# A change to a kernel

A Trainium2 kernel in Tile for eight cores. Each change is traced through the code before it is run; then its result is given, and at the end why.

## The inputs

From the reference program:

~~~python
kernel_name = 'mk_xattn_ffn_d1_seqx_r8_9e6e47'
~~~

The reference program's inputs, by name, type and shape, before any split over the cores:

~~~text
x: bfloat16 [16, 128, 256]
fside_S2_0: bfloat16 [128]
ctx_2048: bfloat16 [16, 128, 256]
L0_xattn_k: bfloat16 [16, 256]
L0_ffn_Wg: bfloat16 [16, 256]
L0_ffn_W1: bfloat16 [16, 176, 256]
L0_ffn_W3: bfloat16 [16, 176, 256]
L0_ffn_W2: bfloat16 [16, 256, 176]
L0_ffn_Ws1: bfloat16 [352, 256]
L0_ffn_Ws3: bfloat16 [352, 256]
L0_ffn_Ws2: bfloat16 [256, 352]
~~~

## The kernel

This version passes the check below. Lines that stand in the diff are not repeated here, as marked.

~~~python
# ... lines 1 to 5 stand in the diff
    get_dma_mask_from_physical,
    logical_to_physical_core_id,
)
AX = ("core_a", "core_b", "hbm")
BF = mybir.dt.bfloat16
F32 = mybir.dt.float32
ALU = mybir.AluOpType
# ... lines 13 to 18 stand in the diff
        "ctx_2048": (None, AX, None),
        "fside_S2_0": (AX,),
        "L0_xattn_k": (AX, None),
    }
def kernel(tc, ins, outs):
    nc = tc.nc
# ... lines 25 to 114 stand in the diff
            fill=1.0, base=0, channel_multiplier=1,
        )
        G.memset(J[:], 0.0)
        G.affine_select(
# ... lines 119 to 357 stand in the diff
~~~

## The check

Each version is built for the chip and then run in the instruction-level simulator with its race detector on. The run must end, and the outputs must be finite and agree with the reference within bounds. A version can fail by a data race, a semaphore race, a deadlock, NaN or inf, wrong values, a read of memory that it has not written, or a refusal by the build. The simulator fills memory that was never written with NaN and refuses most reads of bytes that still belong to an earlier tile. Tile gives a tile its slot at its first write; tiles of one tag take their slots in the order in which the code first writes them, while other ready work may be reordered; a deadlock over slots is found when the kernel is built.

## Change 1, to the kernel above

~~~diff
--- before.py
+++ after.py
@@ -1,5 +1,4 @@
 import concourse.bass as bass
-import concourse.tile as tile
 from concourse import mybir
 from concourse.libnrt import (
     PhysicalAddress,
@@ -13,6 +12,7 @@
 ACTF = mybir.ActivationFunctionType
 X = mybir.AxisListType.X
 GROUPS = [list(range(8))]
+NK = 22
 def input_shard_spec():
     return {
         "x": (None, AX, None),
@@ -25,90 +25,90 @@
     out = outs[0]
     V, S, G, PE, SP = nc.vector, nc.scalar, nc.gpsimd, nc.tensor, nc.sync
     x, ctx = ins["x"], ins["ctx_2048"]
-    kpad = nc.dram_tensor("kpad", [2, 512], BF)
-    gath = nc.dram_tensor("gath", [16, 128, 256], BF)
+    kpad = nc.dram_tensor("kpad", [512], BF)
+    gath = [nc.dram_tensor(f"gath{o}", [16, 8, 8, 256], BF) for o in range(2)]
+    pid = SP.partition_id()
     with tc.sbuf_pool(name="w", bufs=1) as wp, tc.sbuf_pool(
         name="s", bufs=2
-    ) as sp, tc.psum_pool(name="ps", bufs=1) as pp:
+    ) as sp, tc.psum_pool(name="ps", bufs=1) as pp, tc.manual_schedule():
+        HH = [1, 0]
+        dum = wp.tile([128, 512], BF, name="dum")
+        V.memset(dum[:], 0.0)
         xt = wp.tile([128, 2, 256], BF, name="xt")
         ct = wp.tile([128, 2, 256], BF, name="ct")
         skip = wp.tile([128, 2], BF, name="skip")
         Hk = wp.tile([128, 2, 256], BF, name="Hk")
-        z = wp.tile([2, 128], BF, name="z")
-        V.memset(z[:], 0.0)
-        for hh in range(2):
-            SP.dma_start(
-                out=xt[:, hh, :],
-                in_=x[:, 8 * hh : 8 * hh + 8, :].rearrange("b j d -> j b d"),
-            )
-        S.dma_start(out=kpad[:, 128:384], in_=ins["L0_xattn_k"][:, :])
-        S.dma_start(out=kpad[:, 0:128], in_=z[:])
-        for hh in range(2):
-            SP.dma_start(
-                out=ct[:, hh, :],
-                in_=ctx[:, 8 * hh : 8 * hh + 8, :].rearrange("b j d -> j b d"),
-            )
-        fs = ins["fside_S2_0"][:]
-        with nc.allow_non_contiguous_dma(reason="256 skip values"):
-            for hh in range(2):
-                G.dma_start(
-                    out=skip[:, hh : hh + 1],
-                    in_=bass.AP(
-                        tensor=fs.tensor, offset=8 * hh, ap=[[1, 8], [0, 16], [1, 1]]
-                    ),
-                )
-        kp = kpad[:, :]
-        S.dma_start(
-            out=Hk[:],
-            in_=bass.AP(tensor=kp.tensor, offset=1, ap=[[1, 128], [512, 2], [1, 256]]),
-        )
-        NI = 2816
+        def tok(src, o):
+            h = HH[o]
+            return src[:, 8 * h : 8 * h + 8, :].rearrange("b j d -> j b d")
+        SP.dma_start(out=xt[:, 0, :], in_=tok(x, 0))
+        S.dma_start(out=ct[:, 0, :], in_=tok(ctx, 0))
+        SP.dma_start(out=xt[:, 1, :], in_=tok(x, 1))
+        S.dma_start(out=ct[:, 1, :], in_=tok(ctx, 1))
+        kin = ins["L0_xattn_k"][:, :]
+        SP.dma_start(
+            out=Hk[:, 0, :],
+            in_=bass.AP(tensor=kin.tensor, offset=129, ap=[[1, 128], [1, 256]]),
+        )
+        SP.dma_start(
+            out=kpad[:].rearrange("(r c) -> r c", r=2),
+            in_=bass.AP(tensor=kin.tensor, offset=0, ap=[[0, 2], [1, 256]]),
+        )
         WgT = wp.tile([128, 2, 16], BF, name="WgT")
         Ws1T = wp.tile([128, 2, 352], BF, name="Ws1T")
         Ws3T = wp.tile([128, 2, 352], BF, name="Ws3T")
-        W1T = [wp.tile([128, 2, 704], BF, name=f"W1T{q}") for q in range(4)]
-        W3T = [wp.tile([128, 2, 704], BF, name=f"W3T{q}") for q in range(4)]
-        W2n = wp.tile([128, 2, NI], BF, name="W2n")
-        W2T = wp.tile([128, 22, 2, 128], BF, name="W2T")
+        KP = [(0, 4), (4, 10), (10, 16), (16, 22)]
+        W1T = [wp.tile([128, b - a, 2, 128], BF, name=f"W1T{a}") for a, b in KP]
+        W3T = [wp.tile([128, b - a, 2, 128], BF, name=f"W3T{a}") for a, b in KP]
+        W2n = wp.tile([128, 16, 2, 8, NK], BF, name="W2n")
+        W2p = wp.tile([128, 2, NK, 16, 8], BF, name="W2p")
+        W2T = wp.tile([128, NK, 2, 128], BF, name="W2T")
         Ws2n = wp.tile([128, 2, 384], BF, name="Ws2n")
         Ws2T = wp.tile([128, 3, 2, 128], BF, name="Ws2T")
-        w1 = ins["L0_ffn_W1"].rearrange("e i d -> (e i) d")
-        w3 = ins["L0_ffn_W3"].rearrange("e i d -> (e i) d")
-        w2 = ins["L0_ffn_W2"]
-        SP.dma_start_transpose(out=WgT[:], in_=ins["L0_ffn_Wg"][:, :])
+        V.memset(Ws2n[:, :, 352:384], 0.0)
+        w1 = ins["L0_ffn_W1"].rearrange("e (s k) d -> (e s) (k d)", k=NK)
+        w3 = ins["L0_ffn_W3"].rearrange("e (s k) d -> (e s) (k d)", k=NK)
         SP.dma_start_transpose(out=Ws1T[:], in_=ins["L0_ffn_Ws1"][:, :])
         SP.dma_start_transpose(out=Ws3T[:], in_=ins["L0_ffn_Ws3"][:, :])
-        V.memset(Ws2n[:, :, 352:384], 0.0)
-        def ld13(q):
-            SP.dma_start_transpose(out=W1T[q][:], in_=w1[q * 704 : (q + 1) * 704, :])
-            SP.dma_start_transpose(out=W3T[q][:], in_=w3[q * 704 : (q + 1) * 704, :])
-        ld13(0)
         SP.dma_start(
-            out=W2n[:].rearrange("p t (e i) -> p t e i", e=16),
-            in_=w2.rearrange("e (p t) i -> p t e i", t=2),
+            out=Hk[:, 1, :],
+            in_=bass.AP(tensor=kpad[:].tensor, offset=129, ap=[[1, 128], [1, 256]]),
+        )
+        SP.dma_start_transpose(out=WgT[:], in_=ins["L0_ffn_Wg"][:, :])
+        SP.dma_start(
+            out=W2n[:].rearrange("p e t s k -> p e (t s k)"),
+            in_=ins["L0_ffn_W2"].rearrange("e (p t) i -> p e (t i)", t=2),
         )
         SP.dma_start(
             out=Ws2n[:, :, 0:352],
             in_=ins["L0_ffn_Ws2"].rearrange("(p t) i -> p t i", t=2),
         )
-        ld13(1)
+        def ld13(q):
+            a, b = KP[q]
+            for W, w in ((W1T, w1), (W3T, w3)):
+                SP.dma_start_transpose(
+                    out=W[q][:].rearrange("p k c f -> p (k c) f"),
+                    in_=w[:, a * 256 : b * 256],
+                )
+        for q in range(4):
+            ld13(q)
         for t in range(2):
             SP.dma_start_transpose(out=Ws2T[:, :, t, :], in_=Ws2n[:, t, :])
-        ld13(2)
-        for t in range(2):
-            SP.dma_start_transpose(out=W2T[:, 0:11, t, :], in_=W2n[:, t, 0 : 11 * 128])
-        ld13(3)
-        for t in range(2):
-            SP.dma_start_transpose(
-                out=W2T[:, 11:22, t, :], in_=W2n[:, t, 11 * 128 : 22 * 128]
-            )
+        for a, b in ((0, 11), (11, 22)):
+            for t in range(2):
+                SP.dma_start_transpose(
+                    out=W2T[:, a:b, t, :],
+                    in_=W2p[:, t, a:b].rearrange("p k e s -> p (k e s)"),
+                )
         I = wp.tile([128, 128], BF, name="I")
         J = wp.tile([128, 128], BF, name="J")
         Mf = wp.tile([128, 16], F32, name="Mf")
-        M = wp.tile([128, 8, 16], BF, name="M")
-        Sel = wp.tile([16, NI], BF, name="Sel")
-        tie = wp.tile([128, 16], F32, name="tie")
+        M = wp.tile([128, 2, 8, 16], BF, name="M")
+        Sel = wp.tile([16, 16, 8], BF, name="Sel")
+        tie = wp.tile([128, 2, 16], F32, name="tie")
         gm8 = wp.tile([128, 2, 8], F32, name="gm8")
+        mhalf = wp.tile([128, 2], F32, name="mhalf")
+        ebase = wp.tile([128, 32], F32, name="ebase")
         G.memset(I[:], 0.0)
         G.affine_select(
             out=I[:], in_=I[:], pattern=[[-1, 128]], compare_op=ALU.not_equal,
@@ -119,239 +119,380 @@
             out=J[:], in_=J[:], pattern=[[1, 128]], compare_op=ALU.not_equal,
             fill=1.0, base=-127, channel_multiplier=1,
         )
+        G.memset(mhalf[:], -0.5)
+        fs = ins["fside_S2_0"][:]
+        with nc.allow_non_contiguous_dma(reason="256 skip values"):
+            for o in range(2):
+                G.dma_start(
+                    out=skip[:, o : o + 1],
+                    in_=bass.AP(
+                        tensor=fs.tensor, offset=8 * HH[o], ap=[[1, 8], [0, 16], [1, 1]]
+                    ),
+                )
+        V.memset(gm8[:], -1.0)
+        for _ in range(10):
+            dps = pp.tile([128, 512], F32, name="dps", tag="au", bufs=4)
+            PE.matmul(dps[:], lhsT=dum[:, 0:128], rhs=dum[:], start=True, stop=True)
+        T = wp.tile([128, 2, 256], BF, name="T")
+        cT = wp.tile([128, 2, 2, 128], BF, name="cT")
+        vT = wp.tile([128, 2, 2, 128], BF, name="vT")
+        v = wp.tile([128, 2, 256], BF, name="v")
+        w = wp.tile([128, 2, 256], BF, name="wsk")
+        ss = wp.tile([128, 2, 256], BF, name="ss")
+        u = wp.tile([128, 2, 256], BF, name="u")
+        kv = wp.tile([128, 2, 2, 8, 8, 16], BF, name="kv")
+        P = wp.tile([128, 2, 2, 8, 8, 16], BF, name="P")
+        xn = pp.tile([128, 2, 256], F32, name="xn", tag="xn")
+        xs = wp.tile([128, 2, 256], F32, name="xs")
+        hn = wp.tile([128, 2, 256], BF, name="hn")
+        xnT = wp.tile([128, 2, 2, 128], BF, name="xnT")
+        midb = pp.tile([128, 2, 256], F32, name="midb", tag="mid")
+        tpb = pp.tile([128, 4, 2, 128], BF, name="tpb", tag="tp")
+        turn = {"mid": 0, "tp": 0}
+        def mid():
+            turn["mid"] += 1
+            return midb[:, turn["mid"] % 2, :]
+        def tpt():
+            turn["tp"] += 1
+            return tpb[:, turn["tp"] % 4]
+        def hankel(o):
+            G.affine_select(
+                out=Hk[:, o, 0:128], in_=Hk[:, o, 0:128], pattern=[[1, 128]],
+                compare_op=ALU.is_ge, fill=0.0, base=-127, channel_multiplier=1,
+            )
+            Tp = mid()
+            PE.matmul(Tp, lhsT=J[:], rhs=Hk[:, o, :], start=True, stop=True)
+            S.copy(T[:, o, :], Tp)
+        def transp(dst, src, eng):
+            tp = tpt()
+            for c in range(2):
+                PE.transpose(tp[:, c, :], src[:, c * 128 : (c + 1) * 128], I[:])
+            if eng is S:
+                S.copy(dst, tp)
+            else:
+                eng.tensor_copy(dst, tp)
+        def norm(dst, src, mv, r):
+            V.tensor_scalar(dst, src, mv[:, 0:1], r, op0=ALU.subtract, op1=ALU.mult)
+        def mkkv(o, c):
+            V.tensor_tensor(
+                kv[:, o, c],
+                vT[:, o, c, :].rearrange("p (i b) -> p i b", b=16)
+                .unsqueeze(2).to_broadcast([128, 8, 8, 16]),
+                cT[:, o, c, :].rearrange("p (j b) -> p j b", b=16)
+                .unsqueeze(1).to_broadcast([128, 8, 8, 16]),
+                op=ALU.mult,
+            )
+        def conv(o, lc, ih):
+            y = pp.tile([128, 4, 8, 16], F32, name="y", tag="au", bufs=4)
+            isl = slice(4 * ih, 4 * ih + 4)
+            if lc == 0:
+                PE.matmul(y[:], lhsT=T[:, o, 0:128], rhs=kv[:, o, 0, isl],
+                          start=True, stop=True)
+            else:
+                PE.matmul(y[:], lhsT=T[:, o, 128:256], rhs=kv[:, o, 0, isl],
+                          start=True, stop=False)
+                PE.matmul(y[:], lhsT=T[:, o, 0:128], rhs=kv[:, o, 1, isl],
+                          start=False, stop=True)
+            return y
+        def evac(y):
+            yb = sp.tile([128, 4, 8, 16], BF, name="yb", bufs=3)
+            S.copy(yb[:], y[:])
+            return yb
+        def mulx(o, lc, ih, yb):
+            V.tensor_tensor(
+                P[:, o, lc, 4 * ih : 4 * ih + 4],
+                yb[:],
+                cT[:, o, lc, 64 * ih : 64 * ih + 64]
+                .rearrange("p (i b) -> p i b", b=16)
+                .unsqueeze(2).to_broadcast([128, 4, 8, 16]),
+                op=ALU.mult,
+            )
+        def xn0(o):
+            PE.matmul(xn[:, o, :], lhsT=I[:], rhs=xt[:, o, :], start=(o == 0), stop=False,
+                      skip_group_check=True)
+        def summ(o, lc, stop):
+            for i in range(8):
+                PE.matmul(
+                    xn[:, o, lc * 128 : (lc + 1) * 128],
+                    lhsT=P[:, o, lc, i].rearrange("p j b -> p (j b)"),
+                    rhs=I[:], start=False, stop=(stop and i == 7),
+                    skip_group_check=True,
+                )
+        def skipsum(o):
+            Sp = mid()
+            PE.matmul(Sp, lhsT=M[:, o].rearrange("p j b -> p (j b)"), rhs=w[:, o, :],
+                      start=True, stop=True)
+            S.copy(ss[:, o, :], Sp)
+            G.tensor_tensor(u[:, o, :], ss[:, o, :], ct[:, o, :], op=ALU.mult)
+        def addu(o):
+            PE.matmul(xn[:, o, :], lhsT=I[:], rhs=u[:, o, :], start=False, stop=False,
+                      skip_group_check=True)
+        def w2perm(t, a, b):
+            G.tensor_copy(
+                W2p[:, t, a:b],
+                W2n[:, :, t, :, a:b].rearrange("p e s k -> p k e s"),
+            )
+        st = wp.tile([128, 2, 6], F32, name="st")
+        mv = wp.tile([128, 2, 2], F32, name="mv")
+        ve = wp.tile([128, 2], F32, name="ve")
+        rr = wp.tile([128, 2], F32, name="rr")
+        for o in range(2):
+            V.bn_stats(st[:, o, :], xt[:, o, :])
+            V.bn_aggr(mv[:, o, :], st[:, o, :])
+            V.tensor_scalar(ve[:, o : o + 1], mv[:, o, 1:2], 1e-5, None, op0=ALU.add)
+            G.tensor_tensor(rr[:, o : o + 1], ve[:, o : o + 1], mhalf[:, 0:1], op=ALU.pow)
         V.tensor_reduce(
             out=Mf[:], in_=I[:].rearrange("p (j b) -> p b j", b=16), axis=X, op=ALU.add
         )
-        V.tensor_copy(M[:], Mf[:].unsqueeze(1).to_broadcast([128, 8, 16]))
+        for o in range(2):
+            norm(v[:, o, :], xt[:, o, :], mv[:, o, :], rr[:, o : o + 1])
+        hankel(0)
+        transp(cT[:, 0], ct[:, 0, :], S)
+        transp(vT[:, 0], v[:, 0, :], V)
+        transp(cT[:, 1], ct[:, 1, :], S)
+        transp(vT[:, 1], v[:, 1, :], S)
+        hankel(1)
+        for o in range(2):
+            G.tensor_tensor(
+                M[:, o], Mf[:].unsqueeze(1).to_broadcast([128, 8, 16]),
+                skip[:, o : o + 1].unsqueeze(2).to_broadcast([128, 8, 16]), op=ALU.mult,
+            )
+        for o in range(2):
+            G.tensor_tensor(w[:, o, :], v[:, o, :], ct[:, o, :], op=ALU.mult)
+        mkkv(0, 0)
+        mkkv(0, 1)
+        xn0(0)
+        xn0(1)
+        y00, y01 = conv(0, 0, 0), conv(0, 0, 1)
+        y10, y11 = conv(0, 1, 0), conv(0, 1, 1)
+        b00, b01 = evac(y00), evac(y01)
+        mulx(0, 0, 0, b00)
+        skipsum(0)
+        mkkv(1, 0)
+        b10 = evac(y10)
+        mulx(0, 0, 1, b01)
+        b11 = evac(y11)
+        z00, z01 = conv(1, 0, 0), conv(1, 0, 1)
+        summ(0, 0, False)
+        mulx(0, 1, 0, b10)
+        mulx(0, 1, 1, b11)
+        skipsum(1)
+        mkkv(1, 1)
+        c00, c01 = evac(z00), evac(z01)
+        addu(0)
+        summ(0, 1, True)
+        z10, z11 = conv(1, 1, 0), conv(1, 1, 1)
+        mulx(1, 0, 0, c00)
+        st2 = wp.tile([128, 2, 6], F32, name="st2")
+        mv2 = wp.tile([128, 2, 2], F32, name="mv2")
+        ve2 = wp.tile([128, 2], F32, name="ve2")
+        rr2 = wp.tile([128, 2], F32, name="rr2")
+        def ln2a(o):
+            V.bn_stats(st2[:, o, :], xn[:, o, :])
+            V.bn_aggr(mv2[:, o, :], st2[:, o, :])
+            V.tensor_scalar(ve2[:, o : o + 1], mv2[:, o, 1:2], 1e-5, None, op0=ALU.add)
+            G.tensor_tensor(rr2[:, o : o + 1], ve2[:, o : o + 1], mhalf[:, 0:1], op=ALU.pow)
+        def ln2b(o):
+            norm(hn[:, o, :], xn[:, o, :], mv2[:, o, :], rr2[:, o : o + 1])
+        def xnt(o):
+            tp = tpt()
+            for c in range(2):
+                PE.transpose(tp[:, c, :], hn[:, o, c * 128 : (c + 1) * 128], I[:])
+            S.copy(xnT[:, :, o, :], tp)
+        ln2a(0)
+        c10 = evac(z10)
+        mulx(1, 0, 1, c01)
+        summ(1, 0, False)
+        c11 = evac(z11)
+        ln2b(0)
+        mulx(1, 1, 0, c10)
+        mulx(1, 1, 1, c11)
+        addu(1)
+        xnt(0)
+        summ(1, 1, True)
+        H = wp.tile([128, NK + 3, 256], BF, name="H")
+        xr = xnT[:].rearrange("p c h t -> p c (h t)")
+        SH = [(0, 128), (128, 128), (256, 96)]
+        def piece(k):
+            for q, (a, b) in enumerate(KP):
+                if a <= k < b:
+                    return q, k - a
+        def up(ps, slot, wt, n, toks):
+            for c in range(2):
+                PE.matmul(ps[0:n, slot, toks], lhsT=wt(c), rhs=xr[:, c, toks],
+                          start=(c == 0), stop=(c == 1))
+        def sh_up(ps, s, toks):
+            lo, n = SH[s]
+            up(ps, 0, lambda c: Ws1T[:, c, lo : lo + n], n, toks)
+            up(ps, 1, lambda c: Ws3T[:, c, lo : lo + n], n, toks)
+        def r_up(ps, W, kk, toks):
+            for s in range(2):
+                q, kl = piece(2 * kk + s)
+                up(ps, s, lambda c: W[q][:, kl, c, :], 128, toks)
+        A, B, AB = slice(0, 128), slice(128, 256), slice(0, 256)
+        def au(nm):
+            return pp.tile([128, 2, 256], F32, name=nm, tag="au", bufs=4)
+        sa = [au("sau") for _ in range(3)]
+        for s in range(3):
+            sh_up(sa[s], s, A)
+        a0 = au("a")
+        r_up(a0, W1T, 0, A)
+        ln2a(1)
+        S.copy(xs[:, 0, :], xn[:, 0, :])
+        ln2b(1)
+        xnt(1)
+        S.copy(xs[:, 1, :], xn[:, 1, :])
+        G.memset(ebase[:], 2.718281828459045)
+        G.iota(tie[:], pattern=[[0, 2], [1, 16]], base=0, channel_multiplier=0,
+               allow_small_or_imprecise_dtypes=True)
+        V.tensor_scalar(tie[:], tie[:], -(2.0**-22), 1.0, op0=ALU.mult, op1=ALU.add)
         G.memset(Sel[:], 1.0)
         G.affine_select(
-            out=Sel[:], in_=Sel[:], pattern=[[1, NI]], compare_op=ALU.is_ge,
-            fill=0.0, base=0, channel_multiplier=-176,
-        )
-        G.affine_select(
-            out=Sel[:], in_=Sel[:], pattern=[[-1, NI]], compare_op=ALU.is_ge,
-            fill=0.0, base=175, channel_multiplier=176,
-        )
-        G.iota(tie[:], pattern=[[1, 16]], base=0, channel_multiplier=0,
-               allow_small_or_imprecise_dtypes=True)
-        V.tensor_scalar(tie[:], tie[:], -(2.0**-22), 1.0, op0=ALU.mult, op1=ALU.add)
-        V.memset(gm8[:], -1.0)
-        mhalf = wp.tile([128, 1], F32, name="mhalf")
-        G.memset(mhalf[:], -0.5)
-        T = wp.tile([128, 2, 256], BF, name="T")
-        Tp = pp.tile([128, 2, 256], F32, name="Tp", tag="au", bufs=4)
-        PE.matmul(Tp[:], lhsT=J[:], rhs=Hk[:], start=True, stop=True)
-        S.copy(T[:], Tp[:])
-        cT = wp.tile([128, 2, 2, 128], BF, name="cT")
-        vT = wp.tile([128, 2, 2, 128], BF, name="vT")
-        xn = pp.tile([128, 2, 256], F32, name="xn", tag="x", bufs=2)
-        Sp = pp.tile([128, 2, 256], F32, name="Sp", tag="x", bufs=2)
-        xs = wp.tile([128, 2, 256], F32, name="xs")
-        xnT = wp.tile([128, 2, 2, 128], BF, name="xnT")
-        def rstd_of(mv, nm):
-            r = sp.tile([128, 1], F32, name=nm)
-            ve = sp.tile([128, 1], F32, name=nm + "e")
-            V.tensor_scalar(ve[:], mv[:, 1:2], 1e-5, None, op0=ALU.add)
-            G.tensor_tensor(r[:], ve[:], mhalf[:], op=ALU.pow)
-            return r
-        def stats(src, nm):
-            st = sp.tile([128, 6], F32, name=nm + "st")
-            V.bn_stats(st[:], src)
-            mv = sp.tile([128, 2], F32, name=nm + "mv")
-            V.bn_aggr(mv[:], st[:])
-            return mv
-        for hh in range(2):
-            tp = pp.tile([128, 2, 128], BF, name="tp", tag="tp")
+            out=Sel[:], in_=Sel[:], pattern=[[-1, 16], [0, 8]], compare_op=ALU.is_equal,
+            fill=0.0, base=0, channel_multiplier=1,
+        )
+        lg = mid()[:, 0:32].rearrange("p (o f) -> p o f", o=2)
+        for o in range(2):
             for c in range(2):
-                PE.transpose(tp[:, c, :], ct[:, hh, c * 128 : (c + 1) * 128], I[:])
-            S.copy(cT[:, hh, :, :], tp[:])
-        for hh in range(2):
-            mv = stats(xt[:, hh, :], "a")
-            r = rstd_of(mv, "ar")
-            v = sp.tile([128, 256], BF, name="v")
-            V.tensor_scalar(
-                v[:], xt[:, hh, :], mv[:, 0:1], r[:], op0=ALU.subtract, op1=ALU.mult
-            )
-            tp = pp.tile([128, 2, 128], BF, name="tp", tag="tp")
-            for c in range(2):
-                PE.transpose(tp[:, c, :], v[:, c * 128 : (c + 1) * 128], I[:])
-            V.tensor_copy(vT[:, hh, :, :], tp[:])
-            kv = sp.tile([128, 2, 8, 8, 16], BF, name="kv")
-            for c in range(2):
-                V.tensor_tensor(
-                    kv[:, c],
-                    vT[:, hh, c, :].rearrange("p (i b) -> p i b", b=16)
-                    .unsqueeze(2).to_broadcast([128, 8, 8, 16]),
-                    cT[:, hh, c, :].rearrange("p (j b) -> p j b", b=16)
-                    .unsqueeze(1).to_broadcast([128, 8, 8, 16]),
-                    op=ALU.mult,
-                )
-            w = sp.tile([128, 256], BF, name="w")
+                PE.matmul(lg[:, o, :], lhsT=xnT[:, c, o, :], rhs=WgT[:, c, :],
+                          start=(c == 0), stop=(c == 1))
+        for s in range(3):
+            sh_up(sa[s], s, B)
+        r_up(a0, W1T, 0, B)
+        mx = wp.tile([128, 2], F32, name="mx")
+        zz = wp.tile([128, 2, 16], F32, name="zz")
+        e = wp.tile([128, 2, 16], F32, name="e")
+        sm = wp.tile([128, 2], F32, name="sm")
+        rs = wp.tile([128, 2], F32, name="rs")
+        pn = wp.tile([128, 2, 16], F32, name="pn")
+        mk = wp.tile([128, 2, 16], F32, name="mk")
+        g8 = wp.tile([128, 2, 8], F32, name="g8")
+        t8 = wp.tile([128, 2, 8], F32, name="t8")
+        cw = wp.tile([128, 2, 16], BF, name="cw")
+        cTk = wp.tile([16, 2, 128], BF, name="cTk")
+        cb = wp.tile([128, 256], BF, name="cb")
+        V.tensor_reduce(out=mx[:], in_=lg, axis=X, op=ALU.max)
+        V.tensor_tensor(zz[:], lg, mx[:].unsqueeze(2).to_broadcast([128, 2, 16]),
+                        op=ALU.subtract)
+        G.tensor_tensor(e[:], ebase[:].rearrange("p (o f) -> p o f", o=2), zz[:], op=ALU.pow)
+        def sh_act(s):
+            n = SH[s][1]
+            g = sp.tile([128, 256], BF, name="sg", bufs=3)
+            S.activation(g[0:n], sa[s][0:n, 0, :], ACTF.Silu)
+            V.tensor_tensor(H[0:n, NK + s, :], sa[s][0:n, 1, :], g[0:n], op=ALU.mult)
+        sh_act(0)
+        V.tensor_reduce(out=sm[:], in_=e[:], axis=X, op=ALU.add)
+        V.reciprocal(rs[:], sm[:])
+        V.tensor_tensor(pn[:], e[:], tie[:], op=ALU.mult)
+        V.tensor_tensor(pn[:], pn[:], rs[:].unsqueeze(2).to_broadcast([128, 2, 16]),
+                        op=ALU.mult)
+        V.tensor_reduce(
+            out=gm8[:, :, 0:4], in_=pn[:].rearrange("p o (g s) -> p o g s", s=4),
+            axis=X, op=ALU.max,
+        )
+        for o in range(2):
+            V.max(out=g8[:, o, :], in_=gm8[:, o, :])
+        sh_act(1)
+        for o in range(2):
             V.scalar_tensor_tensor(
-                w[:], v[:], skip[:, hh : hh + 1], ct[:, hh, :], op0=ALU.mult, op1=ALU.mult
-            )
-            PE.matmul(Sp[:, hh, :], lhsT=M[:].rearrange("p j b -> p (j b)"), rhs=w[:],
-                      start=True, stop=True)
-            u = sp.tile([128, 256], BF, name="u")
-            V.tensor_tensor(u[:], Sp[:, hh, :], ct[:, hh, :], op=ALU.mult)
-            PE.matmul(xn[:, hh, :], lhsT=I[:], rhs=xt[:, hh, :], start=True, stop=False)
-            PE.matmul(xn[:, hh, :], lhsT=I[:], rhs=u[:], start=False, stop=False)
-            for lc in range(2):
-                P = sp.tile([128, 8, 8, 16], BF, name="P")
-                for ih in range(2):
-                    y = pp.tile([128, 4, 8, 16], F32, name="y", tag="au", bufs=4)
-                    isl = slice(4 * ih, 4 * ih + 4)
-                    if lc == 0:
-                        PE.matmul(y[:], lhsT=T[:, hh, 0:128], rhs=kv[:, 0, isl],
-                                  start=True, stop=True)
+                mk[:, o].rearrange("p (g s) -> p g s", s=4),
+                gm8[:, o, 0:4].unsqueeze(2).to_broadcast([128, 4, 4]),
+                g8[:, o, 1:2],
+                pn[:, o].rearrange("p (g s) -> p g s", s=4),
+                op0=ALU.is_ge, op1=ALU.mult,
+            )
+        for o in range(2):
+            V.max(out=t8[:, o, :], in_=mk[:, o])
+        sh_act(2)
+        for o in range(2):
+            V.scalar_tensor_tensor(cw[:, o], mk[:, o], t8[:, o, 3:4], mk[:, o],
+                                   op0=ALU.is_ge, op1=ALU.mult)
+        for t in range(2):
+            for a in (0, 6, 11, 17):
+                w2perm(t, a, {0: 6, 6: 11, 11: 17, 17: 22}[a])
+        def combine():
+            ctp = tpt()[0:16]
+            for o in range(2):
+                PE.transpose(ctp[:, o, :], cw[:, o], I[:])
+            V.tensor_copy(cTk[:], ctp)
+            cbp = mid()
+            PE.matmul(cbp, lhsT=Sel[:].rearrange("e f s -> e (f s)"),
+                      rhs=cTk[:].rearrange("e o t -> e (o t)"), start=True, stop=True)
+            S.copy(cb[:], cbp)
+        def weigh(kk):
+            hp = H[:, 2 * kk : 2 * kk + 2, :]
+            V.tensor_tensor(hp, hp, cb[:].unsqueeze(1).to_broadcast([128, 2, 256]),
+                            op=ALU.mult)
+        LAG = 3
+        for kk in range(NK // 2):
+            if kk == 0:
+                a = a0
+            else:
+                a = au("a")
+                r_up(a, W1T, kk, AB)
+            b = au("b")
+            r_up(b, W3T, kk, AB)
+            g = sp.tile([128, 2, 256], BF, name="g", bufs=3)
+            S.activation(g[:], a[:], ACTF.Silu)
+            V.tensor_tensor(H[:, 2 * kk : 2 * kk + 2, :], b[:], g[:], op=ALU.mult)
+            if kk == 1:
+                combine()
+            if kk >= LAG:
+                weigh(kk - LAG)
+        for kk in range(NK // 2 - LAG, NK // 2):
+            weigh(kk)
+        op_ = pp.tile([128, 2, 256], F32, name="op", tag="op")
+        ot = wp.tile([128, 2, 256], BF, name="ot")
+        def down(k, n, w2sel, o, first, last):
+            PE.matmul(
+                op_[:, o, :], lhsT=H[0:n, k, o * 128 : (o + 1) * 128],
+                rhs=w2sel.rearrange("p t q -> p (t q)"), start=first, stop=last,
+            )
+        for o in range(2):
+            for s, (_, n) in enumerate(SH):
+                down(NK + s, n, Ws2T[0:n, s], o, s == 0, False)
+            for k in range(NK):
+                down(k, 128, W2T[:, k], o, False, k == NK - 1)
+            V.tensor_tensor(
+                ot[:, o, :].rearrange("p (q t) -> p q t", t=2),
+                op_[:, o, :].rearrange("p (t q) -> p q t", t=2),
+                xs[:, o, :].rearrange("p (q t) -> p q t", t=2),
+                op=ALU.add,
+            )
+        done = wp.tile([128, 2], BF, name="done")
+        G.tensor_copy(done[:], W2T[:, NK - 1, :, 0])
+        with tc.collective(
+            replica_groups=GROUPS,
+            shared_outs=[gath[0][:, :, :, :], gath[1][:, :, :, :], done[:]],
+            sems=2,
+        ) as cc:
+            for o in range(2):
+                recv = cc.sems[o]
+                h = HH[o]
+                for arm in tc.SwitchCoreId([mybir.EngineType.Pool], n=256):
+                    r = arm.logical % 8
+                    base = arm.logical - r
+                    p0 = logical_to_physical_core_id(base, arm.node_id_4)
+                    if r == 0:
+                        tot = 0
+                        for q in range(1, 8):
+                            ph = logical_to_physical_core_id(base + q, arm.node_id_4)
+                            tot += bin(get_dma_mask_from_physical(ph, p0)).count("1")
+                        cc.wait_entry_barrier(synchronizes=[gath[o][:, :, :, :]])
+                        cc.wait_inc(recv, tot, acquire=[gath[o][:, :, :, :]])
                     else:
-                        PE.matmul(y[:], lhsT=T[:, hh, 128:256], rhs=kv[:, 0, isl],
-                                  start=True, stop=False)
-                        PE.matmul(y[:], lhsT=T[:, hh, 0:128], rhs=kv[:, 1, isl],
-                                  start=False, stop=True)
-                    V.tensor_tensor(
-                        P[:, isl],
-                        y[:],
-                        cT[:, hh, lc, 64 * ih : 64 * ih + 64]
-                        .rearrange("p (i b) -> p i b", b=16)
-                        .unsqueeze(2).to_broadcast([128, 4, 8, 16]),
-                        op=ALU.mult,
-                    )
-                for i in range(8):
-                    PE.matmul(
-                        xn[:, hh, lc * 128 : (lc + 1) * 128],
-                        lhsT=P[:, i].rearrange("p j b -> p (j b)"),
-                        rhs=I[:], start=False, stop=(lc == 1 and i == 7),
-                    )
-            mv = stats(xn[:, hh, :], "b")
-            r = rstd_of(mv, "br")
-            h = sp.tile([128, 256], BF, name="hn")
-            V.tensor_scalar(
-                h[:], xn[:, hh, :], mv[:, 0:1], r[:], op0=ALU.subtract, op1=ALU.mult
-            )
-            S.copy(xs[:, hh, :], xn[:, hh, :])
-            tp = pp.tile([128, 2, 128], BF, name="tp", tag="tp")
-            for c in range(2):
-                PE.transpose(tp[:, c, :], h[:, c * 128 : (c + 1) * 128], I[:])
-            S.copy(xnT[:, :, hh, :], tp[:])
-        cTk = wp.tile([16, 2, 128], BF, name="cTk")
-        for hh in range(2):
-            lg = pp.tile([128, 16], F32, name="lg", tag="tp")
-            for c in range(2):
-                PE.matmul(lg[:], lhsT=xnT[:, c, hh, :], rhs=WgT[:, c, :],
-                          start=(c == 0), stop=(c == 1))
-            nm = sp.tile([128, 1], F32, name="nm")
-            V.tensor_reduce(out=nm[:], in_=lg[:], axis=X, op=ALU.max, negate=True)
-            e = sp.tile([128, 16], F32, name="e")
-            ssum = sp.tile([128, 1], F32, name="ssum")
-            S.activation(e[:], lg[:], ACTF.Exp, bias=nm[:], accum_out=ssum[:])
-            rs = sp.tile([128, 1], F32, name="rs")
-            V.reciprocal(rs[:], ssum[:])
-            pn = sp.tile([128, 16], F32, name="pn")
-            V.scalar_tensor_tensor(pn[:], e[:], rs[:], tie[:], op0=ALU.mult, op1=ALU.mult)
-            V.tensor_reduce(
-                out=gm8[:, hh, 0:4], in_=pn[:].rearrange("p (g s) -> p g s", s=4),
-                axis=X, op=ALU.max,
-            )
-            g8 = sp.tile([128, 8], F32, name="g8")
-            V.max(out=g8[:], in_=gm8[:, hh, :])
-            mk = sp.tile([128, 16], F32, name="mk")
-            V.scalar_tensor_tensor(
-                mk[:].rearrange("p (g s) -> p g s", s=4),
-                gm8[:, hh, 0:4].unsqueeze(2).to_broadcast([128, 4, 4]),
-                g8[:, 1:2],
-                pn[:].rearrange("p (g s) -> p g s", s=4),
-                op0=ALU.is_ge, op1=ALU.mult,
-            )
-            t8 = sp.tile([128, 8], F32, name="t8")
-            V.max(out=t8[:], in_=mk[:])
-            cw = sp.tile([128, 16], BF, name="cw")
-            V.scalar_tensor_tensor(cw[:], mk[:], t8[:, 3:4], mk[:], op0=ALU.is_ge,
-                                   op1=ALU.mult)
-            ctp = pp.tile([16, 128], BF, name="ctp", tag="tp")
-            PE.transpose(ctp[:], cw[:], I[:])
-            V.tensor_copy(cTk[:, hh, :], ctp[:])
-        op_ = pp.tile([128, 2, 256], F32, name="op", tag="out")
-        H = wp.tile([128, 25, 256], BF, name="H")
-        xr = xnT[:].rearrange("p c h t -> p c (h t)")
-        def up(ps, slot, wT, lo, n):
-            for c in range(2):
-                PE.matmul(ps[0:n, slot, :], lhsT=wT[:, c, lo : lo + n], rhs=xr[:, c, :],
-                          start=(c == 0), stop=(c == 1))
-        def up_routed(ps, slot, W, k):
-            lo = k * 128
-            q, r = divmod(lo, 704)
-            n0 = min(128, 704 - r)
-            up(ps, slot, W[q], r, n0)
-            if n0 < 128:
-                for c in range(2):
-                    PE.matmul(ps[n0:128, slot, :], lhsT=W[q + 1][:, c, 0 : 128 - n0],
-                              rhs=xr[:, c, :], start=(c == 0), stop=(c == 1))
-        def down(k, n, w2sel, first, last):
-            for hh in range(2):
-                PE.matmul(
-                    op_[:, hh, :], lhsT=H[0:n, k, hh * 128 : (hh + 1) * 128],
-                    rhs=w2sel, start=(first and hh == 0), stop=last,
-                    skip_group_check=True,
-                )
-        for s, (lo, n) in enumerate([(0, 128), (128, 128), (256, 96)]):
-            au = pp.tile([128, 2, 256], F32, name="sau", tag="au", bufs=4)
-            up(au, 0, Ws1T, lo, n)
-            up(au, 1, Ws3T, lo, n)
-            g = sp.tile([128, 256], BF, name="sg")
-            S.activation(g[0:n], au[0:n, 0, :], ACTF.Silu)
-            V.tensor_tensor(H[0:n, 22 + s, :], au[0:n, 1, :], g[0:n], op=ALU.mult)
-        for kk in range(11):
-            a = pp.tile([128, 2, 256], F32, name="a", tag="au", bufs=4)
-            b = pp.tile([128, 2, 256], F32, name="b", tag="au", bufs=4)
-            cbp = pp.tile([128, 2, 256], F32, name="cbp", tag="x", bufs=2)
-            for s in range(2):
-                up_routed(a, s, W1T, 2 * kk + s)
-            for s in range(2):
-                up_routed(b, s, W3T, 2 * kk + s)
-            for s in range(2):
-                k = 2 * kk + s
-                PE.matmul(cbp[:, s, :], lhsT=Sel[:, k * 128 : (k + 1) * 128],
-                          rhs=cTk[:].rearrange("p h t -> p (h t)"), start=True, stop=True)
-            cb = sp.tile([128, 2, 256], BF, name="cb")
-            S.copy(cb[:], cbp[:])
-            g = sp.tile([128, 2, 256], BF, name="g")
-            S.activation(g[:], a[:], ACTF.Silu)
-            t = sp.tile([128, 2, 256], BF, name="t")
-            V.tensor_tensor(t[:], b[:], cb[:], op=ALU.mult)
-            V.tensor_tensor(H[:, 2 * kk : 2 * kk + 2, :], t[:], g[:], op=ALU.mult)
-        for s, n in enumerate([128, 128, 96]):
-            down(22 + s, n, Ws2T[0:n, s].rearrange("p t q -> p (t q)"), s == 0, False)
-        for k in range(22):
-            down(k, 128, W2T[:, k].rearrange("p t q -> p (t q)"), False, k == 21)
-        ot = wp.tile([128, 2, 256], BF, name="ot")
-        for hh in range(2):
-            V.tensor_tensor(
-                ot[:, hh, :].rearrange("p (q t) -> p q t", t=2),
-                op_[:, hh, :].rearrange("p (t q) -> p q t", t=2),
-                xs[:, hh, :].rearrange("p (q t) -> p q t", t=2),
-                op=ALU.add,
-            )
-        with tc.collective(replica_groups=GROUPS, shared_outs=[W2T[:], gath[:, :, :]], sems=1) as cc:
-            (recv,) = cc.sems
-            for arm in tc.SwitchCoreId([mybir.EngineType.Pool], n=256):
-                r = arm.logical % 8
-                p0 = logical_to_physical_core_id(arm.logical - r, arm.node_id_4)
-                pa = PhysicalAddress.from_phys(p0, node_id=arm.node_id_4)
-                mask = get_dma_mask_from_physical(arm.pa.phys, p0)
-                for hh in range(2):
-                    lo = 16 * r + 8 * hh
-                    cc.remote_dma(
-                        gath[:, lo : lo + 8, :].rearrange("b j d -> j b d"),
-                        ot[:, hh, :],
-                        remote_sem=recv, pid=pa.pnc, routing_id=pa.rid,
-                        dma_engine_mask=mask,
-                    )
-                if r == 0:
-                    tot = 0
-                    for rr in range(8):
-                        ph = logical_to_physical_core_id(arm.logical + rr, arm.node_id_4)
-                        tot += 2 * bin(get_dma_mask_from_physical(ph, p0)).count("1")
-                    cc.wait_inc(recv, tot, acquire=[gath[:, :, :]])
-            pid = SP.partition_id()
-            SP.dma_start(out=out[:, :, :], in_=gath[:, :, :], cond=(pid == 0))
+                        pa = PhysicalAddress.from_phys(p0, node_id=arm.node_id_4)
+                        cc.remote_dma(
+                            gath[o][:, r, :, :].rearrange("b j d -> j b d"),
+                            ot[:, o, :],
+                            remote_sem=recv, pid=pa.pnc, routing_id=pa.rid,
+                            dma_engine_mask=get_dma_mask_from_physical(arm.pa.phys, p0),
+                        )
+                ov = out.rearrange("b (r h j) d -> b r h j d", r=8, h=2)
+                SP.dma_start(
+                    out=ov[:, 0, h].rearrange("b j d -> j b d"), in_=ot[:, o, :],
+                    cond=(pid == 0),
+                )
+                SP.dma_start(
+                    out=ov[:, 1:8, h], in_=gath[o][:, 1:8], cond=(pid == 0),
+                )
~~~

### Trace

**Step 1. The hunks in order.**
- Imports lose `tile`; `NK = 22` appears.
- DRAM: `kpad` becomes `[512]`, and `gath` becomes two `[16, 8, 8, 256]` tensors. The body enters `tc.manual_schedule()`, and `HH = [1, 0]` reorders the halves.
- Loads: `Hk` is loaded as two halves. `W1T`/`W3T` are cut by `KP`. `W2n` is `[128, 16, 2, 8, 22]`. A new `W2p` `[128, 2, 22, 16, 8]` feeds `W2T`. All transposes stay on SP.
- Constants: `M` carries skip, `Sel` shrinks to `[16, 16, 8]`, `mhalf` has two columns, and `ebase` is new.
- PSUM tags: `au` (4), `xn`, `mid`, `tp`, `op`.
- Compute: convolution through `yb` (bufs 3), routing, loop of 11 with `weigh`, `down` per half.
- Collective: two semaphores, core 0 keeps its own part locally.

**Step 2. Hankel operand.** Does the new load give the old values? The old value is k[h][p+c-127], zero below. For `o=0` (h=1) the offset 129+p+c equals 256+(p+c-127), row 1, with maximum 511. For `o=1`, `kpad` holds row 0 twice, and 129+p+c again lands in the second copy. Entries with p+c<127 hold other finite data, and `hankel` zeroes them through `base=-127, channel_multiplier=1` on columns 0:128. Columns from 128 on never need it. The operand is equivalent.

**Step 3. PSUM space and shared banks.** Each `au` tile is 2*256*4 = 2048 bytes. Four of them plus `xn`, `midb`, `tpb` (4*2*128*2 = 2048) and `op` make 8 banks, the whole of PSUM. In `xn`, `start=(o == 0)` clears the bits of the whole bank once, so `xn0(1)` without start overwrites columns 256:512. This is the one-`first_mm` idiom that the Trainium skill's PSUM page gives for two groups sharing a bank with disjoint columns. `down` runs half 0 to its `stop` before half 1 starts, so clearing the bits does not hurt finished sums.

**Step 4. Slots.** The `au` writes run y00, y01, y10, y11, then z00. z00 needs y00 evacuated, and `evac(y00)` stands before it. z10 and z11 reuse the slots of y10 and y11, whose `evac` calls precede. `sa[0..2]` and `a0` follow all four z evacuations in slot order. In the loop, `b` at kk=0 and the two tiles of kk=1 need three slots, and `sh_act(0)`, `sh_act(1)` and `sh_act(2)` free those of `sa[0..2]`; `a0`'s slot comes free after the Silu of kk=0. For `yb`, b11 is the fourth tile and needs b00, consumed by `mulx(0, 0, 0, b00)` earlier. No cycle shows up.

**Step 5. Rotating halves.** `mid()` gives halves 1, 0, 1, 0, 1, 0 to the two hankels, the two skipsums, `lg` and `cbp`. `tpt()` gives quarters 1, 2, 3, 0, 1, 2, 3, the last for `ctp` cut to 16 partitions. Each reuse comes after the reader of the earlier use in the code.

**Step 6. Skip and gating.** `M[p,o,j,b] = Mf[p,b]*skip[p,o]`, contracted over p against v*ct, equals the old sum with skip inside `w`. `Sel` keeps 1 where p-f is 0, so `cb[(e s), tok]` is the weight of expert e, the same for every k. `combine()` runs at kk=1 and the first `weigh(0)` at kk=3. No GpSimd instruction has a PSUM operand: `u` reads `ss`, and `e` reads `zz`. These fit.

**Step 7. W1, W3 layout.** Rows are (e s), columns (k d). The transpose yields `W[q][p, k, c, f]` with d = c*128+p and f = (e s). `piece(0)` gives (0,0), `piece(10)` gives (2,0), `piece(21)` gives (3,5). Correct through the last trip.

**Step 8. W2: who writes `W2p` before its first read?** The index algebra is right: `W2p[q,t,k,e,s] = W2n[q,e,t,s,k]`, and its transpose puts (e s) on partitions, matching H. Now the order. The load section holds:

`SP.dma_start_transpose(out=W2T[:, a:b, t, :], in_=W2p[:, t, a:b]...)`

for (0,11) and (11,22), t = 0 and 1. The section just before it writes only `W2n` and `Ws2n`. The sole writer of `W2p` is `w2perm`, with `G.tensor_copy(W2p[:, t, a:b], ...)`. Its calls stand far below, after `cw`:

`for a in (0, 6, 11, 17): w2perm(t, a, ...)`

`def w2perm` itself is also below the transposes. No earlier memset or DMA touches `W2p`.

**Step 9. Can the dependency tracking repair that order?** Dependencies follow the accesses as traced in code. At the four transposes there is no earlier write of `W2p`, so no read-after-write edge exists. The later `w2perm` copies get at most a write-after-read edge, which forces them behind the transposes. On the first trip, t=0, k 0..10: 1408 columns of all 128 partitions are read with nothing in them. The last trip, t=1, k 11..21, is the same. No `W2T` transpose follows the `w2perm` calls, so the permuted data is never used. The read is of memory never written, on every schedule. If it were let through, the NaN filling would reach `W2T`, then `op_` and the output.

**Step 10. Remaining places.** `Ws2n` columns 352:384 are memset before the DMA and the transposes. `gm8` is set to -1 before its first four columns are rewritten. In the collective, core 0 waits for the masks of q = 1..7 only, and each of those cores sends once per semaphore `cc.sems[o]`, so the counts agree. Row 0 of `gath` is neither sent nor read, since the last DMA takes `1:8` and `ot` supplies r=0. `done` is only a two-column copy.

**Step 11. Weighing.** The one certain fault is the read of `W2p` ahead of every write to it. The forecast is a refused read of unwritten memory. Less likely, the same fault shows as NaN in the output, or as a slot the build cannot resolve, because the tile's first write comes after its read.

Verdict before the run: it reads memory that it has not written, or goes out of bounds (chance of passing: 4 in 100).

### Result

The version read memory that it had not written, or went out of bounds.

~~~text
concourse.bass_interp.WorkerFailure: Worker process crashed during simulation: 1 (exit code 1), 2 (exit code 1), 3 (exit code 1), 4 (exit code 1), 5 (exit code 1), 6 (exit code 1), 7 (exit code 1), 8 (exit code 1)
Worker 1 raised RuntimeError: Attempt to read data for sbuf tensor W2p_131 (id: 23) accessed memory that's uninitialized
(The other workers' errors are in this exception's `raised`, and on stderr.)
~~~

## Trying a fix

Steps 8 and 9 found this fault: the uninitialized sbuf tensor `W2p_131` is `W2p`, read by the four `W2T` transposes before any `w2perm` copy. The repair has to issue those transposes after the copies that fill it; a memset would only hide the wrong order.

~~~diff
--- before.py
+++ after.py
@@ -95,10 +95,4 @@
         for t in range(2):
             SP.dma_start_transpose(out=Ws2T[:, :, t, :], in_=Ws2n[:, t, :])
-        for a, b in ((0, 11), (11, 22)):
-            for t in range(2):
-                SP.dma_start_transpose(
-                    out=W2T[:, a:b, t, :],
-                    in_=W2p[:, t, a:b].rearrange("p k e s -> p (k e s)"),
-                )
         I = wp.tile([128, 128], BF, name="I")
         J = wp.tile([128, 128], BF, name="J")
@@ -411,4 +405,10 @@
             for a in (0, 6, 11, 17):
                 w2perm(t, a, {0: 6, 6: 11, 11: 17, 17: 22}[a])
+        for t in range(2):
+            for a, b in ((0, 11), (11, 22)):
+                SP.dma_start_transpose(
+                    out=W2T[:, a:b, t, :],
+                    in_=W2p[:, t, a:b].rearrange("p k e s -> p (k e s)"),
+                )
         def combine():
             ctp = tpt()[0:16]
~~~

Each transpose now follows the two `w2perm` pieces that cover its range of k, so a read-after-write dependency holds it until the data is there, and `down` comes later still. All transposes stay on SP, and no tile or slot is added. The remaining risk is a second fault behind the first, most likely in the collective, where the entry barrier and the two receive counts have not yet run. That risk is moderate, so a pass is the likelier result. Chance of passing: 77 in 100.

The patched version passed the check.

The pass confirms that issuing the four transposes after the `w2perm` loop ends the unwritten read, and that the collective meets the check as it stands (the patched version was not run on a chip). The patch cures the fault and keeps the new layout. It gives up the early place of the `W2T` transposes in the code. The `w2perm` copies, for every k, need only `W2n`, so they and their transposes could also stand earlier.

## Why change 1 failed

The deciding rule is the one in step 9: Tile's dependency tracking orders an access after a write only where that write stands earlier in the code, and the check refuses most reads of bytes that nothing has written, this one included. Before the change the `W2T` transposes read `W2n` itself, and its load stood above them on SP, so a write preceded each read.

A chip would be harmed too: `W2T` would take whatever SBUF held, `w2perm`'s result would never be used, and `down` would multiply by garbage (not run).

The trace in hindsight. Steps 8 and 9 decided it and named the real cause. One statement is false: step 8, "The section just before it writes only `W2n` and `Ws2n`"; that load section also writes `W1T`, `W3T` and `Ws2T`, and the `Ws2T` transposes stand directly before the `W2T` ones. The conclusion is untouched, since none of them writes `W2p`. Step 4's list of `au` writes also leaves out the ten `dps` tiles written before `y00`; nothing reads them, so the reuse it describes still holds. Recounted, the banks (8), the rotations, `piece`, and 11*128 = 1408 hold. The result closes the doubt in step 11 between a refused read, NaN and a slot failure: it was the refused read. The crash came during simulation, so the build had already resolved the slots of step 4. That run ended before it could judge the later steps; the patched version keeps the PSUM and collective lines and passed.

To carry over. When a change puts a new staging tile between a load and its reader, find the tile's writer and check that its call, not its definition, precedes the read in the code, because a later write is only ordered behind the read.
